# A change to a kernel

A Trainium2 kernel in raw Bass. Each change is traced through the code before it is run; then its result is given, and at the end why.

## The inputs

From the reference program:

~~~python
kernel_name = 'mk_recurrent_d2_jaxref_r8_3c6b36'
~~~

The reference program's inputs, by name, type and shape:

~~~text
L0_attn_x: float32 [4, 512, 256]
L0_attn_W_q: float32 [256, 256]
L0_attn_W_kv: float32 [256, 256]
L0_attn_W_o: float32 [256, 256]
L0_ffn_router_w: float32 [64, 256]
L0_ffn_w_gate: float32 [64, 256, 96]
L0_ffn_w_up: float32 [64, 256, 96]
L0_ffn_w_down: float32 [64, 96, 256]
L1_attn_norm_w: float32 [256]
L1_attn_wq: float32 [2048, 256]
L1_attn_wk: float32 [2048, 256]
L1_attn_wv: float32 [2048, 256]
L1_attn_wo: float32 [256, 2048]
L1_attn_qA: float32 [16, 256]
L1_attn_qB: float32 [2048, 16]
L1_attn_kA: float32 [16, 256]
L1_attn_kB: float32 [2048, 16]
L1_attn_vA: float32 [16, 256]
L1_attn_vB: float32 [2048, 16]
L1_attn_oA: float32 [16, 2048]
L1_attn_oB: float32 [256, 16]
L1_ffn_gate_w: float32 [16, 256]
L1_ffn_sgate_w: float32 [1, 256]
L1_ffn_w13: float32 [16, 352, 256]
L1_ffn_w2: float32 [16, 256, 176]
L1_ffn_shared_gate_up_w: float32 [1408, 256]
L1_ffn_shared_down_w: float32 [256, 704]
~~~

## The kernel

This version passes the check below. Parts that the changes do not touch are left out, as marked.

~~~python
from contextlib import ExitStack
import concourse.bass as bass
import numpy as np
from concourse import mybir
F32 = mybir.dt.float32
BF16 = mybir.dt.bfloat16
U32 = mybir.dt.uint32
I32 = mybir.dt.int32
ALU = mybir.AluOpType
ACT = mybir.ActivationFunctionType
AX = mybir.AxisListType
P = 128
T = 2048
NB, SEQ, D = 4, 512, 256
NT = T // P
TPB = SEQ // P
DC = D // P
# ... lines 18 to 26 left out
SCALE = DH ** -0.5
RMS_EPS = 1e-6
# ... lines 29 to 34 stand in the diff
    c = {}
    c["ident"] = np.eye(P)
    c["tri"] = (s[:, None] <= s[None, :])
    c["tri_strict"] = (s[:, None] < s[None, :])
    c["iota"] = np.tile(s[None, :], (P, 1))
    c["pid"] = s[:, None]
    c["tile_id"] = np.tile(np.arange(NT)[None, :], (P, 1))
# ... lines 42 to 48 left out
    back = f / 4 / np.sqrt(2)
# ... lines 50 to 61 left out
def build(nc, io, dbg):
    ctx = ExitStack()
    with ctx:
        def sb(name, shape, dt=F32):
            return ctx.enter_context(nc.sbuf_tensor(name, shape, dt))
        def sem(name):
            return ctx.enter_context(nc.semaphore(name))
        def dram(name, shape, dt=F32):
            return nc.dram_tensor(name, shape, dt, kind="ExternalOutput" if name in dbg else "Internal").ap()
# ... lines 71 to 76 stand in the diff
        tri = sb("tri", [P, P])
        ones = sb("ones", [P, P])
        zrow = sb("zrow", [1, 512])
        tri_bf = sb("tri_bf", [P, P], BF16)
        ones_bf = sb("ones_bf", [P, P], BF16)
        iota = sb("iota", [P, P])
        iota_bf = sb("iota_bf", [P, P], BF16)
        pid = sb("pid", [P, 1])
        tile_id = sb("tile_id", [P, NT])
        x_sb = sb("x_sb", [P, NT, D])
        s_sb = sb("s_sb", [P, NT, D])
        stat6 = sb("stat6", [P, NT, 6])
        st = sb("st", [P, 8, NT])
        rstd, nmr, rms, tmpa, tmpb, var = (st[:, k, :] for k in range(6))
# ... lines 91 to 95 left out
        wv_sb = sb("wv_sb", [P, DC, H1 * DH])
        wo_sb = sb("wo_sb", [P, H1, D])
        dest = sb("dest", [P, NT, K0], U32)
        w8 = sb("w8", [P, NT, K0])
        e8 = sb("e8", [P, NT, K0])
        pos8 = sb("pos8", [P, NT, K0])
# ... lines 102 to 108 stand in the diff
            def __init__(self):
                self.at = 0
# ... lines 111 to 125 left out
        ps = [ctx.enter_context(nc.psum_tensor(f"ps{k}", [P, 512], F32)) for k in range(8)]
# ... lines 127 to 129 left out
        def rest(eng, name):
            eng.sem_inc(turn[name], 1)
        def stage_end(eng, k):
            eng.drain().then_inc(stage, 1)
            eng.wait_ge(stage, 5 * (k + 1))
        CR = 2
        def done(eng, s, t, per=1, cr=CR):
            eng.wait_ge(s, (t + 1 + cr) * per)
        def free(eng, s, t, per=1, cr=CR):
            eng.wait_ge(s, (t + 1) * per)
        AHEAD = 4
        def upto(eng, s, k):
            eng.wait_ge(s, k + 1 + AHEAD)
        names = {}
        def loop_sem(name, by, per=1, cr=CR):
            s = sem(name)
            names.setdefault(by, []).append((s, per * cr))
            return s
        class Landed:
            def __init__(self, name, n=1, buffers=2):
                self.s = [loop_sem(f"{name}{u}", "sp", 16 * n, 1) for u in range(buffers)]
                self.n, self.buffers = n, buffers
            def done(self, eng, t, u):
                eng.wait_ge(self.s[u], 16 * self.n // self.buffers * (t - u) + 32 * self.n)
            def free(self, eng, t, u):
                eng.wait_ge(self.s[u], 16 * self.n // self.buffers * (t - u) + 16 * self.n)
# ... lines 156 to 196 left out
        yg_in = [sem(f"yg_in{u}") for u in range(2)]
        zeroed = sem("zeroed")
        mix_done = loop_sem("mix_done", "dve")
# ... lines 200 to 213 stand in the diff
        swap_rd = loop_sem("swap_rd", "act", 1, AHEAD)
        cos_rd = loop_sem("cos_rd", "dve", 1, AHEAD)
        sin_done = loop_sem("sin_done", "pool", 1, AHEAD)
        rope_done = loop_sem("rope_done", "dve", 1, AHEAD)
        v_ps = loop_sem("v_ps", "pe", 1, AHEAD)
        v_rd = loop_sem("v_rd", "act", 1, AHEAD)
        sc_ps = loop_sem("sc_ps", "pe", 1, AHEAD)
        sm_done = loop_sem("sm_done", "dve", 1, AHEAD)
        pe_done = loop_sem("pe_done", "act", 1, AHEAD)
        pn_done = loop_sem("pn_done", "pool", 1, AHEAD)
        rs_done = loop_sem("rs_done", "dve", 1, AHEAD)
        pt_ps = loop_sem("pt_ps", "pe", 1, AHEAD)
        pt_rd = loop_sem("pt_rd", "dve", 1, AHEAD)
        ot_ps = loop_sem("ot_ps", "pe", 1, AHEAD)
        ot_rd = loop_sem("ot_rd", "dve", 1, AHEAD)
# ... lines 229 to 242 stand in the diff
        RW = Region()
        w0_raw = RW.take(P, 3, DC, D)
        fwd = RW.take(P, DC, D)
        back = RW.take(P, DC, D)
# ... lines 247 to 295 left out
        R5 = Region()
        xn2 = R5.take(P, 2, D)
        hh2 = R5.take(P, 2, D)
        tr5 = R5.take(P, 2, 2, DC, P)
# ... lines 300 to 312 stand in the diff
        mask0 = R6.take(P, KW)
        mask1 = R6.take(P, KW)
        wqk = [R6.take(P, 2, DC, 512) for _ in range(2)]
# ... lines 316 to 327 left out
        oT = [R6.take(P, GH, SEQ) for _ in range(2)]
        R7 = Region()
# ... lines 330 to 341 stand in the diff
            with eng.Fori(0, NPAIR - 1) as i:
                body(i, False)
            body(NPAIR - 1, True)
        def flat(a):
            return a.rearrange("p a b -> p (a b)")
        def row(a):
            return a.rearrange("p a b -> p (a b)")
# ... lines 349 to 362 stand in the diff
        def _(sp):
            credit(sp, "sp")
            for t, name in ((ident, "ident"), (tri, "tri"), (iota, "iota"), (pid, "pid"), (tile_id, "tile_id")):
                sp.dma_start(t[:, :], io[name]).then_inc(consts_in, 16)
            for k, name in enumerate(("wq0", "wkv0", "wo0T")):
                sp.dma_start(w0_raw[:, k], io[name].rearrange("(c p) n -> p c n", p=P)).then_inc(w0_in, 16)
            sp.dma_start(fwd, io["fwd"].rearrange("(c p) n -> p c n", p=P)).then_inc(w0_in, 16)
# ... lines 370 to 374 left out
            for j, (wn, an, bn) in enumerate((("wqT", "qA", "qBT"), ("wkT", "kA", "kBT"), ("wvT", "vA", "vBT"))):
                dst = wqk_raw[:, j] if j < 2 else wv_sb[:, :, :]
# ... lines 377 to 410 left out
            stage_end(sp, 3)
            stage_end(sp, 4)
# ... lines 413 to 422 stand in the diff
                sp.dma_start(dst, io[name]).then_inc(tabs_in, 16)
# ... lines 424 to 428 left out
            with sp.Fori(1, NPAIR) as i:
                for gg in range(2):
                    upto(sp, proj_mm, 2 * GH * (2 * i + gg - 1) - 1)
                    load_group(2 * i + gg, 2 * (i % 2) + gg, i // 2, gg)
            stage_end(sp, 6)
# ... lines 434 to 452 stand in the diff
        def _(pe):
# ... lines 454 to 485 left out
            def front(t, u):
                done(pe, xn_ready, t)
                free(pe, xnT_rd, t)
                for c in range(DC):
                    last = pe.transpose(ps[u][:, c * P:(c + 1) * P], xn[:, u, c * P:(c + 1) * P], ident[:, :])
                last.then_inc(xnT_ps, 1)
                done(pe, xnT_rd, t)
                free(pe, pos_rd, t)
                for c in range(DC):
                    pe.matmul(ps[4 + u][:, 0:E0], xnT[:, u, c], rtT[:, c, :], start=(c == 0), stop=(c == DC - 1))
                for c in range(DC):
                    last = pe.matmul(ps[2 + u][:, :], xnT[:, u, c], wqkv0[:, c, :], start=(c == 0), stop=(c == DC - 1))
                last.then_inc(qkv_ps, 1)
            def back_(t, u):
                done(pe, ohe_ready, t)
                done(pe, lg_rd, t)
                for k in range(K0):
                    pe.matmul(ps[4 + u][:, E0:2 * E0], tri_bf[:, :], ohe[:, u, k], start=(k == 0), stop=(k == K0 - 1))
                for k in range(K0):
                    last = pe.matmul(ps[4 + u][:, 2 * E0:3 * E0], ones_bf[:, :], ohe[:, u, k], start=(k == 0), stop=(k == K0 - 1))
                last.then_inc(pos_ps, 1)
                done(pe, oh_ready, t)
                for k in range(K0):
                    last = pe.matmul(ps[6][:, 0:2 * PAIRS], ohlo[:, u, k], tab_rhs[:, u, k], start=False, stop=False,
                                     skip_group_check=True)
                last.then_inc(tab_mm, 1)
# ... lines 512 to 564 left out
            def front5(t, u):
                done(pe, xn2_ready, t)
                free(pe, tr5_rd, t)
                for k, a in ((0, hh2), (1, xn2)):
# ... lines 569 to 582 stand in the diff
                    upto(pe, swap_rd, 2 * h + s - 2)
# ... lines 584 to 656 left out
                        output(n, 2 * (i % 2) + gg, gg, 0 if last_pair and gg else 1)
# ... lines 658 to 693 stand in the diff
            for n in range(24):
# ... lines 695 to 697 left out
                nc.scalar.activation(a, a, ACT.Copy, scale=norm_w[:, m:m + 1]).then_inc(lora_scaled, 1)
# ... lines 699 to 701 left out
            def front(t, u):
                free(act, xnT_ps, t)
                xn_stored.free(act, t, u)
                nc.scalar.activation(xn[:, u], row(x_sb[:, bass.ds(t, 1), :]), ACT.Identity,
                                     bias=nmr[:, bass.ds(t, 1)], scale=rstd[:, bass.ds(t, 1)]).then_inc(xn_ready, 1)
                done(act, xnT_ps, t)
                free(act, qkv_ps, t)
                nc.scalar.activation(flat(xnT[:, u]), ps[u][:, 0:D], ACT.Copy).then_inc(xnT_rd, 1)
                done(act, qkv_ps, t)
                free(act, exp_done, t)
                free(act, oh_ready, t)
                nc.scalar.activation(lg[:, u], ps[4 + u][:, 0:E0], ACT.Copy).then_inc(lg_rd, 1)
                nc.scalar.activation(row(qkv[:, bass.ds(t, 1), :]), ps[2 + u][:, :], ACT.Copy).then_inc(qkv_rd, 1)
            def back_(t, u):
                done(act, top_ready, t)
                nc.scalar.activation(junk[:, u], lg[:, u], ACT.Exp, bias=negm[:, u], accum_out=zsum[:, bass.ds(t, 1)])
                nc.scalar.activation(row(e8[:, bass.ds(t, 1), :]), mx[:, u], ACT.Exp, bias=negm[:, u]).then_inc(exp_done, 1)
# ... lines 719 to 741 left out
            with act.Fori(0, NT // 2) as i:
                for u in range(2):
# ... lines 744 to 746 left out
                    nc.scalar.activation(g0[:, u], mix[:, u], ACT.Silu).then_inc(g_ready, 1)
            act.wait_ge(var_ready, 2)
            nc.scalar.activation(tmpa, var, ACT.Sqrt).then_inc(std_ready, 1)
# ... lines 750 to 774 stand in the diff
                    k = 2 * h + s
                    upto(act, cos_rd, k)
                    upto(act, rope_done, k - 2)
                    nc.scalar.activation(qk_s[0:64, s], ps[s][64:P, :], ACT.Copy)
                    nc.scalar.activation(qk_s[64:P, s], ps[s][0:64, :], ACT.Copy).then_inc(swap_rd, 1)
# ... lines 780 to 795 left out
            def pair(i, last_pair):
                for k in range(2 * GH):
# ... lines 798 to 802 left out
                    if not (last_pair and gg):
# ... lines 804 to 834 stand in the diff
                nc.vector.tensor_copy(wo0[:, m, :], ps[2 + m][:, 0:D])
            dve.wait_ge(lora_in, 16 * 13)
            for n in range(24):
# ... lines 838 to 840 left out
                nc.vector.scalar_tensor_tensor(a, ps[4 + n % 4][:, :], 1.0 / RANK, a, ALU.mult, ALU.add).then_inc(lora_add, 1)
# ... lines 842 to 989 left out
            nc.vector.tensor_scalar(tmpb, tmpb, RMS_EPS, None, ALU.add)
            dve.drain().then_inc(var_ready, 1)
# ... lines 992 to 1021 stand in the diff
                nc.vector.memset(pp[u][:, :, 0:P - WIN], 0.0)
            dve.wait_ge(tabs_in, 64)
            def cosine(h, s):
                upto(dve, proj_mm, 2 * h + s)
                upto(dve, rope_done, 2 * h + s - 2)
                nc.vector.tensor_tensor(qk_c[:, s], ps[s][:, :], cos, ALU.mult).then_inc(cos_rd, 1)
            def turned(h, u, s):
                upto(dve, sin_done, 2 * h + s)
                upto(dve, sc_ps, h - 2)
                dst = qr[:, u] if s == 0 else kr[:, u, WIN:WIN + SEQ]
# ... lines 1032 to 1057 left out
            def pair(i, last_pair):
                for k in range(2 * GH):
# ... lines 1060 to 1076 left out
                    if hh == GH - 1:
                        for half in range(2):
                            upto(dve, op_ps, 2 * n + half)
                            a = s_sb[:, bass.ds(i // 2 * TPB + 2 * half, 2), :]
                            nc.vector.tensor_tensor(a, ps[2 if half == 0 else 7][:, :].rearrange("p (a d) -> p a d", a=2), a, ALU.add)\
                                .then_inc(op_rd, 1)
# ... lines 1083 to 1104 stand in the diff
            stage_end(pool, 0)
            with pool.Fori(0, NT // 2) as i:
# ... lines 1107 to 1167 left out
            def pair(i, last_pair):
                for k in range(2 * GH):
# ... lines 1170 to 1172 left out
                    if not (last_pair and k >= 2 * GH - 2):
# ... lines 1174 to 1179 stand in the diff
    from concourse.bass_utils import run_bass_kernel_spmd
    a = {k: np.ascontiguousarray(v) for k, v in inputs.items()}
    E, I2, I = E1, 2 * F1, F1
    gu = a["L1_ffn_shared_gate_up_w"]
    shared = gu.reshape(2, NS, F1, D).transpose(1, 0, 2, 3).reshape(NS, 2 * F1, D)
    w13 = np.concatenate([a["L1_ffn_w13"], shared], 0)
# ... lines 1186 to 1200 left out
    io = {k: nc.dram_tensor(f"in_{k}", v.shape, F32, kind="ExternalInput").ap() for k, v in laid.items()}
# ... lines 1202 to 1205 left out
~~~

## The check

Each version is built for the chip and then run in the instruction-level simulator with its race detector on. The run must end, and the outputs must be finite and agree with the reference within bounds. A version can fail by a data race, a semaphore race, a deadlock, NaN or inf, wrong values, a read of memory that it has not written, or a refusal by the build. The simulator fills memory that was never written with NaN and refuses most reads of bytes that still belong to an earlier tile.

## Change 1, to the kernel above

~~~diff
--- before.py
+++ after.py
@@ -29,6 +29,8 @@
 E1, K1, F1, FS = 16, 4, 176, 704
 NS = FS // F1
 EA = E1 + NS
+XT = T * K1 // P + E1
+XSLOTS = XT * P
 KW = P + WIN
 def constants():
     s = np.arange(P)
@@ -71,6 +73,8 @@
         xn_d = dram("xn_d", (T, D))
         y0_d = dram("y0_d", (SLOTS, D))
         wqk_d = dram("wqk_d", (NG, P, 2, DC, 512))
+        xn2_d = dram("xn2_d", (T, D))
+        y1_d = dram("y1_d", (XSLOTS, D))
         hT_d = dram("hT_d", (NT, P, DC, P))
         xT_d = dram("xT_d", (NT, P, DC, P))
         ident = sb("ident", [P, P])
@@ -102,7 +106,11 @@
         zsum = sb("zsum", [P, NT])
         rz = sb("rz", [P, NT])
         idx0 = sb("idx0", [P, PAIRS], U32)
-        coef = sb("coef", [P, NT, EA])
+        dest1 = sb("dest1", [P, NT, K1], U32)
+        w4 = sb("w4", [P, NT, K1])
+        gate1 = sb("gate1", [P, NT])
+        idx1 = sb("idx1", [P, XT], U32)
+        etab = sb("etab", [1, XT], I32)
         ARENA = 98 * 256
         arena = sb("arena", [P, ARENA])
         class Region:
@@ -200,14 +208,15 @@
         g_ready = loop_sem("g_ready", "act")
         x1_done = loop_sem("x1_done", "dve")
         xn2_ready = loop_sem("xn2_ready", "act")
+        xn2_kept = loop_sem("xn2_kept", "dve")
+        xn2_out = Landed("xn2_out")
         tr5_ps = loop_sem("tr5_ps", "pe")
         tr5_rd = loop_sem("tr5_rd", "act")
         tr5_out = Landed("tr5_out", 2)
         lg5_ps = loop_sem("lg5_ps", "pe")
-        lg5_rd = loop_sem("lg5_rd", "act")
-        top5_ready = loop_sem("top5_ready", "dve")
-        exp5_done = loop_sem("exp5_done", "act")
-        rt5_done = loop_sem("rt5_done", "dve")
+        lg5_rd = loop_sem("lg5_rd", "dve")
+        chosen, counted, ranked, exp5_in, exp5_done, table_in, table_mm = (
+            sem(n) for n in ("chosen", "counted", "ranked", "exp5_in", "exp5_done", "table_in", "table_mm"))
         tabs_in = sem("tabs_in")
         h_in = Landed("h_in", 2)
         proj_mm = loop_sem("proj_mm", "pe", 1, AHEAD)
@@ -229,14 +238,29 @@
         op_ps = loop_sem("op_ps", "pe", 1, AHEAD)
         op_rd = loop_sem("op_rd", "dve", 1, AHEAD)
         w13_in = sem("w13_in")
-        xT_in = Landed("xT_in")
-        gu1_ps = loop_sem("gu1_ps", "pe")
-        sg1_ready = loop_sem("sg1_ready", "act")
-        h1_ready = loop_sem("h1_ready", "dve")
-        h1T_ps = loop_sem("h1T_ps", "pe")
-        h1T_rd = loop_sem("h1T_rd", "act")
-        dn_mm = loop_sem("dn_mm", "pe")
-        y1_ps = loop_sem("y1_ps", "pe", 1, 1)
+        ic7_ready = loop_sem("ic7_ready", "pool", 1, AHEAD)
+        xs_in = [sem(f"xs_in{u}") for u in range(4)]
+        xsT_ps = loop_sem("xsT_ps", "pe", 1, AHEAD)
+        xsT_rd = loop_sem("xsT_rd", "act", 1, AHEAD)
+        gu1_ps = loop_sem("gu1_ps", "pe", 1, AHEAD)
+        sg1_ready = loop_sem("sg1_ready", "act", 1, AHEAD)
+        h1_ready = loop_sem("h1_ready", "dve", 1, AHEAD)
+        h1T_ps = loop_sem("h1T_ps", "pe", 1, AHEAD)
+        h1T_rd = loop_sem("h1T_rd", "act", 1, AHEAD)
+        y1_ps = loop_sem("y1_ps", "pe", 1, AHEAD)
+        y1_rd = loop_sem("y1_rd", "dve", 1, AHEAD)
+        y1_out = Landed("y1_out", 1, 4)
+        xT_in = Landed("xT_in", 1, 4)
+        xT_used = loop_sem("xT_used", "pe", 1, AHEAD)
+        gus_ps = loop_sem("gus_ps", "pe", 1, AHEAD)
+        sgs_ready = loop_sem("sgs_ready", "act", 1, AHEAD)
+        hs_ready = loop_sem("hs_ready", "dve", 1, AHEAD)
+        hsT_ps = loop_sem("hsT_ps", "pe", 1, AHEAD)
+        hsT_rd = loop_sem("hsT_rd", "act", 1, AHEAD)
+        ys_ps = loop_sem("ys_ps", "pe", 1, AHEAD)
+        ic8_ready = loop_sem("ic8_ready", "pool")
+        yr_in = [sem(f"yr_in{u}") for u in range(2)]
+        sum_done = loop_sem("sum_done", "dve")
         g1_ready = loop_sem("g1_ready", "act")
         fin_ready = loop_sem("fin_ready", "dve")
         out_done = Landed("out_done")
@@ -300,13 +324,30 @@
         lg5 = R5.take(P, 2, E1 + 1)
         mx5 = R5.take(P, 2, 8)
         mi5 = R5.take(P, 2, 8, dt=U32)
-        idf5 = R5.take(P, 2, 8)
-        negm5 = R5.take(P, 2, 1)
-        ex5 = R5.take(P, 2, E1)
-        z5 = R5.take(P, 2, 2)
-        oh5 = R5.take(P, K1, E1)
-        mk5 = R5.take(P, E1)
-        sc5 = R5.take(P, 2, 2)
+        lgA = R5.take(P, NT, E1 + 1)
+        mxA = R5.take(P, NT, K1)
+        idA = R5.take(P, NT, K1)
+        exA = R5.take(P, NT, E1)
+        zA = R5.take(P, NT)
+        sgA = R5.take(P, NT)
+        ohA = R5.take(P, NT, K1, E1, dt=BF16)
+        mkA = R5.take(P, NT, E1, dt=BF16)
+        cnt = [R5.take(P, NT, E1) for _ in range(3)]
+        rank = R5.take(P, NT, E1)
+        ntl_i = R5.take(P, E1, dt=I32)
+        ntl = [R5.take(P, E1) for _ in range(3)]
+        prodA = R5.take(P, NT, K1, E1)
+        dstA = R5.take(P, NT * K1)
+        tileA = R5.take(P, NT * K1)
+        dstI = R5.take(P, NT * K1, dt=I32)
+        loA = R5.take(P, NT * K1, dt=I32)
+        hiA = R5.take(P, NT * K1, dt=I32)
+        ohloA = R5.take(P, NT * K1, P, dt=BF16)
+        ohhiA = R5.take(P, NT * K1, XT, dt=BF16)
+        tab5 = R5.take(P, NT * K1, 2 * XT, dt=BF16)
+        tab5f = R5.take(P, XT)
+        etmp = R5.take(1, XT, E1)
+        etf = R5.take(1, XT)
         R6 = Region()
         cos = R6.take(P, SEQ)
         sin = R6.take(P, SEQ)
@@ -330,12 +371,21 @@
         w13 = R7.take(P, DC, EA, 2 * F1)
         w2a = R7.take(P, EA, D)
         w2b = R7.take(F1 - P, EA, D)
-        xT = sb("xT", [P, 2, DC, P])
+        wv_flat = wv_sb[:, :, :].rearrange("p c n -> p (c n)")
+        wo_flat = wo_sb[:, :, :].rearrange("p h n -> p (h n)")
+        xs = wv_flat[:, 0:4 * D].rearrange("p (u d) -> p u d", u=4)
+        y1s = wv_flat[:, 4 * D:8 * D].rearrange("p (u d) -> p u d", u=4)
+        yr = wv_flat[:, 8 * D:16 * D].rearrange("p (u k d) -> p u k d", u=2, k=K1)
+        xsT = wo_flat[:, 0:4 * D].rearrange("p (u c n) -> p u c n", u=4, c=DC)
+        mix1 = wo_flat[:, 4 * D:6 * D].rearrange("p (u d) -> p u d", u=2)
+        h1T = wo_flat[:, 8 * D:10 * D].rearrange("p (u n) -> p u n", u=2)
+        g1 = wo_flat[:, 10 * D:12 * D].rearrange("p (u d) -> p u d", u=2)
+        fin = wo_flat[:, 6 * D:8 * D].rearrange("p (u d) -> p u d", u=2)
+        xT = wo_flat[:, 12 * D:16 * D].rearrange("p (u c n) -> p u c n", u=4, c=DC)
+        ic7 = sb("ic7", [P, 4], U32)
+        ic8 = sb("ic8", [P, 2, K1], U32)
         sg1 = sb("sg1", [P, 2, F1])
         h1 = sb("h1", [P, 2, F1])
-        h1T = sb("h1T", [P, 2, 2 * P])
-        g1 = sb("g1", [P, 2, D])
-        fin = sb("fin", [P, 2, D])
         block = ctx.enter_context(nc.Block())
         NPAIR = NB * NG // 2
         def by_pairs(eng, body):
@@ -349,14 +399,14 @@
         def credit(eng, name):
             for s, n in names.get(name, []):
                 eng.sem_inc(s, n)
-        def pipelined(front, back, eng):
+        def pipelined(front, back, eng, front_last=None):
             front(0, 0)
             with eng.Fori(0, NT // 2 - 1) as i:
                 front(2 * i + 1, 1)
                 back(2 * i, 0)
                 front(2 * i + 2, 0)
                 back(2 * i + 1, 1)
-            front(NT - 1, 1)
+            (front_last or front)(NT - 1, 1)
             back(NT - 2, 0)
             back(NT - 1, 1)
         @block.sync
@@ -413,10 +463,13 @@
             with sp.Fori(0, NT // 2) as i:
                 for u in range(2):
                     t = 2 * i + u
+                    done(sp, xn2_ready, t)
+                    sp.dma_start(xn2_d[bass.ds(t * P, P), :], xn2[:, u]).then_inc(xn2_out.s[u], 16)
                     done(sp, tr5_rd, t)
                     sp.dma_start(hT_d[bass.ds(t, 1)].rearrange("a p c n -> p (a c) n"), tr5[:, u, 0]).then_inc(tr5_out.s[u], 16)
                     sp.dma_start(xT_d[bass.ds(t, 1)].rearrange("a p c n -> p (a c) n"), tr5[:, u, 1]).then_inc(tr5_out.s[u], 16)
             for u in range(2):
+                xn2_out.done(sp, NT - 2 + u, u)
                 tr5_out.done(sp, NT - 2 + u, u)
             stage_end(sp, 5)
             for dst, name in ((cos, "cos"), (sin, "sin"), (mask0, "mask_first"), (mask1, "mask")):
@@ -434,19 +487,30 @@
             sp.dma_start(w13, io["w13T"].rearrange("(c p) e f -> p c e f", p=P)).then_inc(w13_in, 16)
             sp.dma_start(w2a, io["w2T"][:, 0:P, :].rearrange("e f d -> f e d")).then_inc(w13_in, 16)
             sp.dma_start(w2b, io["w2T"][:, P:F1, :].rearrange("e f d -> f e d")).then_inc(w13_in, 16)
-            for u in range(2):
-                sp.dma_start(xT[:, u], xT_d[u]).then_inc(xT_in.s[u], 16)
-            with sp.Fori(0, NT // 2 - 1) as i:
-                for u in range(2):
-                    t = 2 * i + u
-                    done(sp, y1_ps, t, 1, 1)
-                    sp.dma_start(xT[:, u], xT_d[bass.ds(t + 2, 1)].rearrange("a p c n -> p (a c) n")).then_inc(xT_in.s[u], 16)
-                    done(sp, fin_ready, t)
-                    sp.dma_start(io["out"][bass.ds(t * P, P), :], fin[:, u]).then_inc(out_done.s[u], 16)
-            for u in range(2):
-                t = NT - 2 + u
+            with sp.Fori(0, XT // 4) as i:
+                for u in range(4):
+                    j = 4 * i + u
+                    upto(sp, y1_rd, j)
+                    sp.dma_start(y1_d[bass.ds(j * P, P), :], y1s[:, u]).then_inc(y1_out.s[u], 16)
+            for u in range(4):
+                y1_out.done(sp, XT - 4 + u, u)
+            stage_end(sp, 7)
+            def load_xT(t, u):
+                upto(sp, xT_used, t - 4)
+                sp.dma_start(xT[:, u], xT_d[bass.ds(t, 1)].rearrange("a p c n -> p (a c) n")).then_inc(xT_in.s[u], 16)
+            def store_out(t, u):
                 done(sp, fin_ready, t)
-                sp.dma_start(io["out"][t * P:(t + 1) * P, :], fin[:, u]).then_inc(out_done.s[u], 16)
+                sp.dma_start(io["out"][bass.ds(t * P, P), :], fin[:, u]).then_inc(out_done.s[u], 16)
+            for t in range(3):
+                load_xT(t, t)
+            with sp.Fori(0, NT // 4 - 1) as i:
+                for k in range(4):
+                    load_xT(4 * i + k + 3, (k + 3) % 4)
+                    store_out(4 * i + k, k % 2)
+            for k in range(4):
+                if k == 0:
+                    load_xT(NT - 1, 3)
+                store_out(NT - 4 + k, k % 2)
             for u in range(2):
                 out_done.done(sp, NT - 2 + u, u)
         @block.tensor
@@ -569,14 +633,20 @@
                     for c in range(DC):
                         last = pe.transpose(ps[u][:, (2 * k + c) * P:(2 * k + c + 1) * P], a[:, u, c * P:(c + 1) * P], ident[:, :])
                 last.then_inc(tr5_ps, 1)
+            def back5(t, u):
                 done(pe, tr5_rd, t)
                 free(pe, lg5_rd, t)
                 for c in range(DC):
                     last = pe.matmul(ps[2 + u][:, 0:E1 + 1], tr5[:, u, 1, c], gtT[:, c, :], start=(c == 0), stop=(c == DC - 1))
                 last.then_inc(lg5_ps, 1)
-            with pe.Fori(0, NT // 2) as i:
-                for u in range(2):
-                    front5(2 * i + u, u)
+            pipelined(front5, back5, pe)
+            pe.wait_ge(chosen, 1)
+            pe.matmul(ps[4][:, 0:NT * E1], tri_bf[:, :], flat(mkA), start=True, stop=True)
+            pe.matmul(ps[5][:, 0:NT * E1], ones_bf[:, :], flat(mkA), start=True, stop=True).then_inc(counted, 1)
+            pe.wait_ge(table_in, 1)
+            for n in range(NT * K1):
+                last = pe.matmul(ps[6][:, 0:2 * XT], ohloA[:, n], tab5[:, n], start=(n == 0), stop=(n == NT * K1 - 1))
+            last.then_inc(table_mm, 1)
             stage_end(pe, 5)
             def project(h, gg, hh):
                 for s in range(2):
@@ -658,36 +728,80 @@
             by_pairs(pe, pair)
             stage_end(pe, 6)
             pe.wait_ge(w13_in, 48)
-            with pe.Fori(0, NT // 2) as i:
-                for u in range(2):
-                    t = 2 * i + u
+            def expert_of(j):
+                return pe.value_load(etab[0:1, bass.ds(j, 1)], min_val=0, max_val=E1 - 1)
+            def rows_in(i, j, u):
+                pe.wait_ge(xs_in[u], 16 * (i + 1))
+                upto(pe, xsT_rd, j - 2)
+                for c in range(DC):
+                    last = pe.transpose(ps[u % 2][:, c * P:(c + 1) * P], xs[:, u, c * P:(c + 1) * P], ident[:, :])
+                last.then_inc(xsT_ps, 1)
+            def up_proj(e, lhs, bank):
+                for c in range(DC):
+                    last = pe.matmul(ps[bank][:, 0:2 * F1], lhs[:, c], w13[:, c, bass.ds(e, 1), :].rearrange("p a f -> p (a f)"),
+                                     start=(c == 0), stop=(c == DC - 1))
+                return last
+            def turn_h(u):
+                pe.transpose(ps[4 + u][:, 0:P], h1[:, u, 0:P], ident[:, :])
+                return pe.transpose(ps[4 + u][0:F1 - P, P:2 * P], h1[:, u, P:F1], ident[:, :])
+            def down_proj(e, u, bank, start, stop):
+                pe.matmul(ps[bank][:, 0:D], h1T[:, u, 0:P], w2a[:, bass.ds(e, 1), :].rearrange("p a d -> p (a d)"),
+                          start=start, stop=False)
+                return pe.matmul(ps[bank][:, 0:D], h1T[0:F1 - P, u, P:2 * P],
+                                 w2b[:, bass.ds(e, 1), :].rearrange("p a d -> p (a d)"), start=False, stop=stop)
+            def routed_up(j, u):
+                e = expert_of(j)
+                upto(pe, xsT_rd, j)
+                upto(pe, h1_ready, j - 2)
+                up_proj(e, xsT[:, u], 2 + u % 2).then_inc(gu1_ps, 1)
+            def routed(i, k, last_tiles):
+                j = 4 * i + k
+                if not (last_tiles and k >= 2):
+                    rows_in(i + (k + 2) // 4, j + 2, (k + 2) % 4)
+                upto(pe, h1_ready, j)
+                upto(pe, h1T_rd, j - 2)
+                turn_h(k % 2).then_inc(h1T_ps, 1)
+                if not (last_tiles and k == 3):
+                    routed_up(j + 1, (k + 1) % 4)
+                e = expert_of(j)
+                upto(pe, h1T_rd, j)
+                upto(pe, y1_rd, j - 2)
+                down_proj(e, k % 2, 6 + k % 2, True, True).then_inc(y1_ps, 1)
+            rows_in(0, 0, 0)
+            rows_in(0, 1, 1)
+            routed_up(0, 0)
+            with pe.Fori(0, XT // 4 - 1) as i:
+                for k in range(4):
+                    routed(i, k, False)
+            for k in range(4):
+                routed(XT // 4 - 1, k, True)
+            stage_end(pe, 7)
+            def shared_up(t, q, u):
+                n = NS * t + q
+                if q == 0:
                     xT_in.done(pe, t, u)
-                    free(pe, fin_ready, t)
-                    pe.matmul(ps[6 + u][:, 0:D], zrow[:, 0:P], zrow[:, 0:D], start=True, stop=False, skip_group_check=True)
-                    with pe.Fori(0, EA // 2) as j:
-                        n = t * EA + 2 * j
-                        for v in range(2):
-                            e = 2 * j + v
-                            free(pe, h1_ready, n + v)
-                            for c in range(DC):
-                                last = pe.matmul(ps[v][:, 0:2 * F1], xT[:, u, c, :], w13[:, c, bass.ds(e, 1), :].rearrange("p a f -> p (a f)"),
-                                                 start=(c == 0), stop=(c == DC - 1))
-                            last.then_inc(gu1_ps, 1)
-                        for v in range(2):
-                            done(pe, h1_ready, n + v)
-                            free(pe, h1T_rd, n + v)
-                            pe.transpose(ps[2 + v][:, 0:P], h1[:, v, 0:P], ident[:, :])
-                            pe.transpose(ps[2 + v][0:F1 - P, P:2 * P], h1[:, v, P:F1], ident[:, :]).then_inc(h1T_ps, 1)
-                        for v in range(2):
-                            e = 2 * j + v
-                            done(pe, h1T_rd, n + v)
-                            pe.matmul(ps[6 + u][:, 0:D], h1T[:, v, 0:P], w2a[:, bass.ds(e, 1), :].rearrange("p a d -> p (a d)"),
-                                      start=False, stop=False, skip_group_check=True)
-                            pe.matmul(ps[6 + u][:, 0:D], h1T[0:F1 - P, v, P:2 * P],
-                                      w2b[:, bass.ds(e, 1), :].rearrange("p a d -> p (a d)"),
-                                      start=False, stop=False, skip_group_check=True).then_inc(dn_mm, 1)
-                    pe.matmul(ps[6 + u][:, 0:D], zrow[:, 0:P], zrow[:, 0:D], start=False, stop=True,
-                              skip_group_check=True).then_inc(y1_ps, 1)
+                upto(pe, hs_ready, n - 2)
+                up_proj(E1 + q, xT[:, u], 2 + q % 2).then_inc(gus_ps, 1)
+            def shared(t, u, last_tile):
+                for q in range(NS):
+                    n = NS * t + q
+                    if not (last_tile and q == NS - 1):
+                        shared_up(t + (q + 1) // NS, (q + 1) % NS, (u + (q + 1) // NS) % 4)
+                    upto(pe, hs_ready, n)
+                    upto(pe, hsT_rd, n - 2)
+                    turn_h(q % 2).then_inc(hsT_ps, 1)
+                    if q == NS - 1:
+                        pe.sem_inc(xT_used, 1)
+                    if q == 0:
+                        free(pe, sum_done, t)
+                    upto(pe, hsT_rd, n)
+                    down_proj(E1 + q, q % 2, 6 + u % 2, q == 0, q == NS - 1).then_inc(ys_ps, 1)
+            shared_up(0, 0, 0)
+            with pe.Fori(0, NT // 4 - 1) as i:
+                for k in range(4):
+                    shared(4 * i + k, k, False)
+            for k in range(4):
+                shared(NT - 4 + k, k, k == 3)
         @block.scalar
         def _(act):
             credit(act, "act")
@@ -750,25 +864,25 @@
             act.wait_ge(var_ready, 3)
             nc.scalar.activation(tmpb, tmpb, ACT.Sqrt).then_inc(std_ready, 1)
             stage_end(act, 4)
-            with act.Fori(0, NT // 2) as i:
-                for u in range(2):
-                    t = 2 * i + u
-                    free(act, tr5_ps, t)
-                    nc.scalar.activation(xn2[:, u], row(x_sb[:, bass.ds(t, 1), :]), ACT.Identity,
-                                         bias=nmr[:, bass.ds(t, 1)], scale=rstd[:, bass.ds(t, 1)])
-                    act.drain()
-                    nc.scalar.activation(hh2[:, u], xn2[:, u], ACT.Copy, scale=rms[:, bass.ds(t, 1)])
-                    nc.scalar.activation(row(s_sb[:, bass.ds(t, 1), :]), xn2[:, u], ACT.Copy).then_inc(xn2_ready, 1)
-                    done(act, tr5_ps, t)
-                    tr5_out.free(act, t, u)
-                    free(act, lg5_ps, t)
-                    nc.scalar.activation(tr5[:, u].rearrange("p a b c -> p (a b c)"), ps[u][:, :], ACT.Copy).then_inc(tr5_rd, 1)
-                    done(act, lg5_ps, t)
-                    free(act, rt5_done, t)
-                    nc.scalar.activation(lg5[:, u], ps[2 + u][:, 0:E1 + 1], ACT.Copy).then_inc(lg5_rd, 1)
-                    done(act, top5_ready, t)
-                    nc.scalar.activation(ex5[:, u], lg5[:, u, 0:E1], ACT.Exp, bias=negm5[:, u], accum_out=z5[:, u, 0:1])
-                    nc.scalar.activation(z5[:, u, 1:2], lg5[:, u, E1:E1 + 1], ACT.Exp, scale=-1.0).then_inc(exp5_done, 1)
+            def front(t, u):
+                free(act, tr5_ps, t)
+                free(act, xn2_kept, t)
+                xn2_out.free(act, t, u)
+                nc.scalar.activation(xn2[:, u], row(x_sb[:, bass.ds(t, 1), :]), ACT.Identity,
+                                     bias=nmr[:, bass.ds(t, 1)], scale=rstd[:, bass.ds(t, 1)])
+                act.drain()
+                nc.scalar.activation(hh2[:, u], xn2[:, u], ACT.Copy, scale=rms[:, bass.ds(t, 1)]).then_inc(xn2_ready, 1)
+            def back_(t, u):
+                done(act, tr5_ps, t)
+                tr5_out.free(act, t, u)
+                free(act, lg5_ps, t)
+                nc.scalar.activation(tr5[:, u].rearrange("p a b c -> p (a b c)"), ps[u][:, :], ACT.Copy).then_inc(tr5_rd, 1)
+            pipelined(front, back_, act)
+            act.wait_ge(exp5_in, 1)
+            nc.scalar.activation(flat(exA), flat(exA), ACT.Exp)
+            nc.scalar.activation(flat(w4[:, :, :]), flat(w4[:, :, :]), ACT.Exp)
+            nc.scalar.activation(sgA, lgA[:, :, E1], ACT.Exp, scale=-1.0)
+            act.drain().then_inc(exp5_done, 1)
             stage_end(act, 5)
             def swap(h):
                 for s in range(2):
@@ -804,31 +918,56 @@
                         value_out(n + 1, 1 - gg, hh)
             by_pairs(act, pair)
             stage_end(act, 6)
-            with act.Fori(0, NT // 2) as i:
-                for u in range(2):
-                    t = 2 * i + u
-                    with act.Fori(0, EA // 2) as j:
-                        n = t * EA + 2 * j
-                        for v in range(2):
-                            done(act, gu1_ps, n + v)
-                            free(act, h1_ready, n + v)
-                            nc.scalar.activation(sg1[:, v], ps[v][:, 0:F1], ACT.Silu).then_inc(sg1_ready, 1)
-                        for v in range(2):
-                            done(act, h1T_ps, n + v)
-                            free(act, dn_mm, n + v)
-                            nc.scalar.activation(h1T[:, v, 0:P], ps[2 + v][:, 0:P], ACT.Copy)
-                            nc.scalar.activation(h1T[0:F1 - P, v, P:2 * P], ps[2 + v][0:F1 - P, P:2 * P], ACT.Copy)
-                            act.drain().then_inc(h1T_rd, 1)
-                    done(act, y1_ps, t, 1, 1)
-                    free(act, fin_ready, t)
-                    nc.scalar.activation(g1[:, u], ps[6 + u][:, 0:D], ACT.Silu).then_inc(g1_ready, 1)
+            def evacuate(dst, src):
+                nc.scalar.activation(dst, src, ACT.Copy)
+            def rows_out(j, u):
+                upto(act, xsT_ps, j)
+                upto(act, gu1_ps, j - 4)
+                nc.scalar.activation(flat(xsT[:, u]), ps[u % 2][:, 0:D], ACT.Copy).then_inc(xsT_rd, 1)
+            def gate_out(s_in, s_free, s_out, j, u):
+                upto(act, s_in, j)
+                upto(act, s_free, j - 2)
+                nc.scalar.activation(sg1[:, u], ps[2 + u][:, 0:F1], ACT.Silu).then_inc(s_out, 1)
+            def h_out(s_in, s_free, s_out, j, u):
+                upto(act, s_in, j)
+                upto(act, s_free, j - 2)
+                nc.scalar.activation(h1T[:, u, 0:P], ps[4 + u][:, 0:P], ACT.Copy)
+                nc.scalar.activation(h1T[0:F1 - P, u, P:2 * P], ps[4 + u][0:F1 - P, P:2 * P], ACT.Copy)
+                act.drain().then_inc(s_out, 1)
+            def routed(i, k, last_tiles):
+                j = 4 * i + k
+                if not (last_tiles and k >= 2):
+                    rows_out(j + 2, (k + 2) % 4)
+                h_out(h1T_ps, y1_ps, h1T_rd, j, k % 2)
+                if not (last_tiles and k == 3):
+                    gate_out(gu1_ps, h1_ready, sg1_ready, j + 1, (k + 1) % 2)
+            rows_out(0, 0)
+            rows_out(1, 1)
+            gate_out(gu1_ps, h1_ready, sg1_ready, 0, 0)
+            with act.Fori(0, XT // 4 - 1) as i:
+                for k in range(4):
+                    routed(i, k, False)
+            for k in range(4):
+                routed(XT // 4 - 1, k, True)
+            stage_end(act, 7)
+            def shared(t, u, last_tile=False):
+                for q in range(NS):
+                    n = NS * t + q
+                    if not (last_tile and q == NS - 1):
+                        gate_out(gus_ps, hs_ready, sgs_ready, n + 1, (q + 1) % 2)
+                    h_out(hsT_ps, ys_ps, hsT_rd, n, q % 2)
+            def out_gate(t, u):
+                done(act, sum_done, t)
+                free(act, fin_ready, t)
+                nc.scalar.activation(g1[:, u], mix1[:, u], ACT.Silu).then_inc(g1_ready, 1)
+            gate_out(gus_ps, hs_ready, sgs_ready, 0, 0)
+            pipelined(shared, out_gate, act, lambda t, u: shared(t, u, True))
         @block.vector
         def _(dve):
             credit(dve, "dve")
             nc.vector.memset(ones[:, :], 1.0).then_inc(setup, 1)
             nc.vector.memset(zrow[:, :], 0.0).then_inc(setup, 1)
             nc.vector.memset(ones_bf[:, :], 1.0).then_inc(setup, 1)
-            nc.vector.memset(coef[:, :, :], 0.0)
             dve.wait_ge(w0_mm, 1)
             for m in range(DC):
                 nc.vector.tensor_copy(wqkv0[:, m, :], ps[m][:, :])
@@ -992,30 +1131,100 @@
             dve.wait_ge(std_ready, 3)
             nc.vector.reciprocal(rms, tmpb)
             stage_end(dve, 4)
-            with dve.Fori(0, NT // 2) as i:
-                for u in range(2):
-                    t = 2 * i + u
-                    done(dve, lg5_rd, t)
-                    free(dve, exp5_done, t)
-                    rest(dve, "dve")
-                    nc.vector.max(mx5[:, u], lg5[:, u, 0:E1])
+            def front5(t, u):
+                done(dve, xn2_ready, t)
+                nc.vector.tensor_copy(row(s_sb[:, bass.ds(t, 1), :]), xn2[:, u]).then_inc(xn2_kept, 1)
+            def back5(t, u):
+                done(dve, lg5_ps, t)
+                nc.vector.tensor_copy(lg5[:, u], ps[2 + u][:, 0:E1 + 1]).then_inc(lg5_rd, 1)
+                dve.drain()
+                nc.vector.max(mx5[:, u], lg5[:, u, 0:E1])
+                nc.vector.tensor_copy(row(lgA[:, bass.ds(t, 1), :]), lg5[:, u])
+                dve.drain()
+                nc.vector.max_index(mi5[:, u], mx5[:, u], lg5[:, u, 0:E1])
+                nc.vector.tensor_copy(row(mxA[:, bass.ds(t, 1), :]), mx5[:, u, 0:K1])
+                dve.drain()
+                nc.vector.tensor_copy(row(idA[:, bass.ds(t, 1), :]), mi5[:, u, 0:K1])
+            pipelined(front5, back5, dve)
+            dve.drain()
+            nc.vector.tensor_tensor(exA, lgA[:, :, 0:E1], mxA[:, :, 0:1].to_broadcast([P, NT, E1]), ALU.subtract)
+            nc.vector.tensor_tensor(w4[:, :, :], mxA, mxA[:, :, 0:1].to_broadcast([P, NT, K1]), ALU.subtract)
+            dve.drain().then_inc(exp5_in, 1)
+            for n in range(0, NT, 4):
+                nc.vector.tensor_tensor(ohA[:, n:n + 4].rearrange("p n k e -> p (n k) e"),
+                                        iota_bf[:, 0:E1].unsqueeze(1).to_broadcast([P, 4 * K1, E1]),
+                                        flat(idA[:, n:n + 4]).unsqueeze(2).to_broadcast([P, 4 * K1, E1]), ALU.is_equal)
+            dve.drain()
+            nc.vector.tensor_tensor(mkA, ohA[:, :, 0], ohA[:, :, 1], ALU.add)
+            nc.vector.tensor_tensor(rank, ohA[:, :, 2], ohA[:, :, 3], ALU.add)
+            dve.drain()
+            nc.vector.tensor_tensor(mkA, mkA, rank, ALU.add)
+            dve.drain().then_inc(chosen, 1)
+            dve.wait_ge(counted, 1)
+            nc.vector.tensor_copy(flat(rank), ps[4][:, 0:NT * E1])
+            nc.vector.tensor_copy(flat(cnt[0]), ps[5][:, 0:NT * E1])
+            def running(a, b, n, at):
+                step = 1
+                while step < n:
                     dve.drain()
-                    nc.vector.max_index(mi5[:, u], mx5[:, u], lg5[:, u, 0:E1])
-                    nc.vector.tensor_scalar(negm5[:, u], mx5[:, u, 0:1], -1.0, None, ALU.mult).then_inc(top5_ready, 1)
-                    dve.drain()
-                    nc.vector.tensor_copy(idf5[:, u], mi5[:, u])
-                    dve.drain()
-                    nc.vector.tensor_tensor(oh5, iota[:, 0:E1].unsqueeze(1).to_broadcast([P, K1, E1]),
-                                            idf5[:, u, 0:K1].unsqueeze(2).to_broadcast([P, K1, E1]), ALU.is_equal)
-                    dve.drain()
-                    nc.vector.tensor_reduce(mk5, oh5.rearrange("p k e -> p e k"), AX.X, ALU.add)
-                    done(dve, exp5_done, t)
-                    nc.vector.tensor_scalar(z5[:, u, 1:2], z5[:, u, 1:2], 1.0, None, ALU.add)
-                    dve.drain()
-                    nc.vector.reciprocal(sc5[:, u], z5[:, u])
-                    dve.drain()
-                    nc.vector.scalar_tensor_tensor(row(coef[:, bass.ds(t, 1), 0:E1]), ex5[:, u], sc5[:, u, 0:1], mk5, ALU.mult, ALU.mult)
-                    nc.vector.tensor_scalar(row(coef[:, bass.ds(t, 1), E1:EA]), ones[:, 0:NS], sc5[:, u, 1:2], None, ALU.mult).then_inc(rt5_done, 1)
+                    nc.vector.tensor_tensor(at(b, step, n), at(a, step, n), at(a, 0, n - step), ALU.add)
+                    nc.vector.tensor_copy(at(b, 0, step), at(a, 0, step))
+                    a, b, step = b, a, 2 * step
+                dve.drain()
+                return a
+            nc.vector.tensor_copy(cnt[2], cnt[0])
+            upto_tile = running(cnt[2], cnt[1], NT, lambda a, lo, hi: a[:, lo:hi])
+            nc.vector.tensor_scalar(ntl_i, upto_tile[:, NT - 1], float(P - 1), None, ALU.add)
+            dve.drain()
+            nc.vector.tensor_scalar(ntl_i, ntl_i, 7, None, ALU.arith_shift_right)
+            dve.drain()
+            nc.vector.tensor_copy(ntl[0], ntl_i)
+            nc.vector.tensor_copy(ntl[2], ntl_i)
+            upto_expert = running(ntl[2], ntl[1], E1, lambda a, lo, hi: a[:, lo:hi])
+            nc.vector.tensor_tensor(ntl[0], upto_expert, ntl[0], ALU.subtract)
+            nc.vector.tensor_tensor(rank, rank, upto_tile, ALU.add)
+            nc.vector.tensor_tensor(etmp, iota[0:1, 0:XT].unsqueeze(2).to_broadcast([1, XT, E1]),
+                                    upto_expert[0:1].unsqueeze(1).to_broadcast([1, XT, E1]), ALU.is_ge)
+            dve.drain()
+            nc.vector.tensor_reduce(etf, etmp, AX.X, ALU.add)
+            nc.vector.tensor_tensor(rank, rank, cnt[0], ALU.subtract)
+            nc.vector.tensor_scalar(ntl[0], ntl[0], float(P), None, ALU.mult)
+            dve.drain()
+            nc.vector.tensor_scalar(etab[:, :], etf, float(E1 - 1), None, ALU.min)
+            nc.vector.tensor_tensor(rank, rank, ntl[0].unsqueeze(1).to_broadcast([P, NT, E1]), ALU.add)
+            dve.drain()
+            for k in range(K1):
+                nc.vector.tensor_tensor(prodA[:, :, k], ohA[:, :, k], rank, ALU.mult)
+            dve.drain()
+            nc.vector.tensor_reduce(dstA, prodA.rearrange("p n k e -> p (n k) e"), AX.X, ALU.add)
+            dve.drain()
+            nc.vector.tensor_copy(flat(dest1[:, :, :]), dstA)
+            nc.vector.tensor_copy(dstI, dstA)
+            nc.vector.tensor_copy(tileA.rearrange("p (n k) -> p n k", k=K1), tile_id[:, :].unsqueeze(2).to_broadcast([P, NT, K1]))
+            dve.drain()
+            nc.vector.tensor_scalar(loA, dstI, P - 1, None, ALU.bitwise_and)
+            nc.vector.tensor_scalar(hiA, dstI, 7, None, ALU.arith_shift_right)
+            dve.drain()
+            nc.vector.tensor_tensor(ohloA, iota_bf[:, :].unsqueeze(1).to_broadcast([P, NT * K1, P]),
+                                    loA.unsqueeze(2).to_broadcast([P, NT * K1, P]), ALU.is_equal)
+            nc.vector.tensor_tensor(ohhiA, iota_bf[:, 0:XT].unsqueeze(1).to_broadcast([P, NT * K1, XT]),
+                                    hiA.unsqueeze(2).to_broadcast([P, NT * K1, XT]), ALU.is_equal)
+            dve.drain()
+            nc.vector.tensor_scalar(tab5[:, :, 0:XT], ohhiA, pid[:, 0:1], None, ALU.mult)
+            nc.vector.tensor_tensor(tab5[:, :, XT:2 * XT], ohhiA, tileA.unsqueeze(2).to_broadcast([P, NT * K1, XT]), ALU.mult)
+            dve.drain().then_inc(table_in, 1)
+            dve.wait_ge(exp5_done, 1)
+            nc.vector.tensor_reduce(zA, exA, AX.X, ALU.add)
+            nc.vector.tensor_scalar(sgA, sgA, 1.0, None, ALU.add)
+            dve.drain()
+            nc.vector.reciprocal(zA, zA)
+            nc.vector.reciprocal(gate1[:, :], sgA)
+            dve.drain()
+            nc.vector.tensor_tensor(w4[:, :, :], w4[:, :, :], zA.unsqueeze(2).to_broadcast([P, NT, K1]), ALU.mult)
+            dve.wait_ge(table_mm, 1)
+            nc.vector.tensor_copy(tab5f, ps[6][:, 0:XT])
+            dve.drain()
+            nc.vector.scalar_tensor_tensor(idx1[:, :], ps[6][:, XT:2 * XT], float(P), tab5f, ALU.mult, ALU.add)
             stage_end(dve, 5)
             nc.vector.memset(kr[:, :, 0:WIN], 0.0)
             for u in range(2):
@@ -1083,22 +1292,46 @@
                             dve.drain()
             by_pairs(dve, pair)
             stage_end(dve, 6)
-            with dve.Fori(0, NT // 2) as i:
-                for u in range(2):
-                    t = 2 * i + u
-                    with dve.Fori(0, EA // 2) as j:
-                        n = t * EA + 2 * j
-                        for v in range(2):
-                            done(dve, sg1_ready, n + v)
-                            free(dve, h1T_ps, n + v)
-                            nc.vector.scalar_tensor_tensor(h1[:, v], sg1[:, v],
-                                                           coef[:, bass.ds(t, 1), bass.ds(2 * j + v, 1)].rearrange("p a b -> p (a b)"),
-                                                           ps[v][:, F1:2 * F1], ALU.mult, ALU.mult).then_inc(h1_ready, 1)
-                    done(dve, g1_ready, t)
-                    out_done.free(dve, t, u)
-                    nc.vector.tensor_tensor(g1[:, u], g1[:, u], row(s_sb[:, bass.ds(t, 1), :]), ALU.mult)
+            def product(s_in, s_free, s_out, j, u):
+                upto(dve, s_in, j)
+                upto(dve, s_free, j - 2)
+                nc.vector.tensor_tensor(h1[:, u], sg1[:, u], ps[2 + u][:, F1:2 * F1], ALU.mult).then_inc(s_out, 1)
+            def routed(i, k, last_tiles):
+                j = 4 * i + k
+                if not (last_tiles and k == 3):
+                    product(sg1_ready, h1T_ps, h1_ready, j + 1, (k + 1) % 2)
+                upto(dve, y1_ps, j)
+                y1_out.free(dve, j, k)
+                nc.vector.tensor_copy(y1s[:, k], ps[6 + k % 2][:, 0:D]).then_inc(y1_rd, 1)
+            product(sg1_ready, h1T_ps, h1_ready, 0, 0)
+            with dve.Fori(0, XT // 4 - 1) as i:
+                for k in range(4):
+                    routed(i, k, False)
+            for k in range(4):
+                routed(XT // 4 - 1, k, True)
+            stage_end(dve, 7)
+            def shared(t, u, last_tile=False):
+                for q in range(NS):
+                    if not (last_tile and q == NS - 1):
+                        product(sgs_ready, hsT_ps, hs_ready, NS * t + q + 1, (q + 1) % 2)
+            def sum_up(t, u):
+                upto(dve, ys_ps, NS * t + NS - 1)
+                dve.wait_ge(yr_in[u], 16 * K1 // 2 * (t - u) + 16 * K1)
+                free(dve, g1_ready, t)
+                nc.vector.tensor_scalar(mix1[:, u], ps[6 + u][:, 0:D], gate1[:, bass.ds(t, 1)], None, ALU.mult)
+                for k in range(K1):
                     dve.drain()
-                    nc.vector.tensor_tensor(fin[:, u], row(x_sb[:, bass.ds(t, 1), :]), g1[:, u], ALU.add).then_inc(fin_ready, 1)
+                    last = nc.vector.scalar_tensor_tensor(mix1[:, u], yr[:, u, k],
+                                                          w4[:, bass.ds(t, 1), k:k + 1].rearrange("p a b -> p (a b)"), mix1[:, u],
+                                                          ALU.mult, ALU.add)
+                last.then_inc(sum_done, 1)
+                done(dve, g1_ready, t)
+                out_done.free(dve, t, u)
+                nc.vector.tensor_tensor(g1[:, u], g1[:, u], row(s_sb[:, bass.ds(t, 1), :]), ALU.mult)
+                dve.drain()
+                nc.vector.tensor_tensor(fin[:, u], row(x_sb[:, bass.ds(t, 1), :]), g1[:, u], ALU.add).then_inc(fin_ready, 1)
+            product(sgs_ready, hsT_ps, hs_ready, 0, 0)
+            pipelined(shared, sum_up, dve, lambda t, u: shared(t, u, True))
         @block.gpsimd
         def _(pool):
             credit(pool, "pool")
@@ -1174,6 +1407,26 @@
                         sine(h + 2)
             by_pairs(pool, pair)
             stage_end(pool, 6)
+            with pool.Fori(0, XT // 4) as i:
+                for u in range(4):
+                    j = 4 * i + u
+                    upto(pool, xsT_ps, j - 4)
+                    rest(pool, "pool")
+                    nc.gpsimd.tensor_copy(ic7[:, u:u + 1], idx1[:, bass.ds(j, 1)]).then_inc(ic7_ready, 1)
+                    upto(pool, ic7_ready, j)
+                    rest(pool, "pool")
+                    pool.indirect_dma_start(xs[:, u], None, xn2_d, bass.IndirectOffsetOnAxis(ap=ic7[:, u:u + 1], axis=0)).then_inc(xs_in[u], 16)
+            stage_end(pool, 7)
+            with pool.Fori(0, NT // 2) as i:
+                for u in range(2):
+                    t = 2 * i + u
+                    free(pool, sum_done, t)
+                    rest(pool, "pool")
+                    nc.gpsimd.tensor_copy(ic8[:, u], row(dest1[:, bass.ds(t, 1), :])).then_inc(ic8_ready, 1)
+                    done(pool, ic8_ready, t)
+                    rest(pool, "pool")
+                    for k in range(K1):
+                        pool.indirect_dma_start(yr[:, u, k], None, y1_d, bass.IndirectOffsetOnAxis(ap=ic8[:, u, k:k + 1], axis=0)).then_inc(yr_in[u], 16)
 DEBUG = ()
 def kernel(**inputs):
     import concourse.bacc as bacc
~~~

### Trace

1. Hunks in diff order.
   - Constants: XT = 2048*4/128 + 16 = 80, XSLOTS = 10240.
   - DRAM: xn2_d and y1_d.
   - SBUF: coef goes; dest1, w4, gate1, idx1 and etab arrive.
   - Semaphores: stage 5 gets xn2_kept, xn2_out, chosen, counted, ranked, exp5_in, exp5_done, table_in and table_mm. Stages 7 and 8 get new families.
   - R5 gains batched tables. Stage 7/8 buffers become views of wv_sb and wo_sb.
   - `pipelined` gains front_last.
   - SP stores xn2, y1s and fin, and loads xT.
   - PE: front5/back5 split, counts in ps[4] and ps[5], table in ps[6], then routed and shared experts.
   - ACT: batched Exp, then gates and evacuations.
   - DVE: routing tables (cnt, ntl, rank, idx1), routed products, final sum.
   - Pool: gathers of xn2_d and y1_d.

2. Does R5 fit? ARENA is 25088 words. With bf16 packed: xn2, hh2 and tr5 take 2048; lg5, mx5 and mi5 66; lgA 272; mxA and idA 128; exA 256; zA and sgA 32; ohA 512; mkA 128; cnt 768; rank 256; ntl_i and ntl 64; prodA 1024; five 64-word arrays 320; ohloA 4096; ohhiA 2560; tab5 5120; tab5f, etmp and etf 1440. The total is 19090, about 24 KB under the limit. How `take` packs a bf16 array is in left-out lines.

3. Stage 5 front and back. ACT writes xn2[:, u] after `free(act, xn2_kept, t)`, `free(act, tr5_ps, t)` and `xn2_out.free(act, t, u)`. DVE, PE and SP are the three readers. For t=2, the waits require tile 0's copy, transposes and store. DVE fills lg5 from ps[2+u] after `done(dve, lg5_ps, t)`, and PE reuses the bank after `free(pe, lg5_rd, t)`. A `dve.drain()` lies between lg5 and max, between max and max_index, and between max_index and the idA copy. These close.

4. Batched selection. `pipelined(front5, back5, dve)` is followed by `dve.drain()`, so lgA, mxA and idA are settled before exA and w4. exp5_in rises from a drain. ohA is drained before the additions, and the two halves (mkA and rank) are drained before their sum. `dve.drain().then_inc(chosen, 1)` covers mkA. PE then writes ps[4] and ps[5], each 256 fp32 columns inside one bank, and increments counted on the second matmul. The Trainium skill's TensorE page says matmuls complete in program order, so ps[4] is complete as well.

5. After `dve.wait_ge(counted, 1)` the next DVE instructions, in emitted order, are:
   - `nc.vector.tensor_copy(flat(rank), ps[4][:, 0:NT * E1])`
   - `nc.vector.tensor_copy(flat(cnt[0]), ps[5][:, 0:NT * E1])`
   - `nc.vector.tensor_copy(cnt[2], cnt[0])`

   The `def running` text between the last two emits nothing. The second copy writes 256 words per partition of cnt[0], and the third reads exactly those words. Does anything order them? Neither a drain nor a semaphore wait stands between; the first drain in `running` comes after the third copy has been issued. The Trainium skill's VectorE page states that the pipeline flush does not make a same-engine read after write safe: with no semaphore between consecutive operations, stale reads were measured. A drain or wait is therefore needed here and is absent. This is an unordered read after write, present on every schedule.

6. Could an earlier wait cover it? `counted` orders only PE's writes of ps[4] and ps[5] before the two PSUM copies. The rank copy precedes the producer, so it is not an intervening operation either. The pair stays open.

7. The rest of that block. For NT=16, `running` uses steps 1, 2, 4 and 8, drains before each, and ends with a drain on cnt[2]. ntl_i is drained after each of its writes. ntl[2] is read only after the drain inside the second call. rank gets the upto_tile addition, drain, cnt[0] subtraction, drain, base addition, drain. prodA, dstA, dstI, loA/hiA, one-hots and tab5 are each drained before use. zA and sgA are drained before reciprocal, and again before w4 is scaled. tab5f is drained before idx1. Only cnt[0] to cnt[2] lacks its fence.

8. Table matmul: 64 matmuls of [128,128] by [128,160] bf16 into ps[6][:, 0:160]. Values go up to 127 and 15, exact in bf16. start is at n=0, stop at n=63, and DVE reads after table_mm. Padding slots give index 0, a valid row.

9. Stage 7, XT//4 = 20 trips. Pool at j=4 waits for xsT_ps of j=0, so xs[:,0] and ic7 column 0 are free; the wait for j=0's transposes also implies its gather landed. PE waits xs_in[u] at 16*(i+1), with one DMA in flight per slot. At j=0 rows_in(0) and rows_in(1) precede routed_up(0). On the last trip k=2 and k=3 skip rows_in, and k=3 skips routed_up. ps[2+u] is rewritten after h1_ready of j-2, ps[4+u] after h1T_rd of j-2, and ps[6+u] after y1_rd of j-2. No cycle appears.

10. Stage 8. yr_in[u] needs 64 for t=0 and 128 for t=2. All four gathers of a tile must land, and Pool waits sum_done of t-2 before reusing the slot. `pe.sem_inc(xT_used, 1)` is a sequencer increment, which could run ahead of a matmul. However, `upto(pe, hs_ready, n)` just before it follows gus_ps of the tile's last up projection through ACT and DVE, so xT is already read. mix1 is drained before every accumulation.

11. Weighing: capacity, banks, gathers and counts close on the printed lines. The certain defect is the unfenced cnt[0] write followed by its read into cnt[2]. The race detector should meet it in stage 5, before any output value is compared. Expected outcome: a data race.

Verdict before the run: it fails with a data race (chance of passing: 7 in 100).

### Result

The version failed with a data race.

~~~text
RaceCondition: Single-core race (core 0)
READ(arena) without proper synchronization with prior op WRITE(arena) which is DVE instruction #870, but this READ is only synchronized with DVE instructions through #868.
Prior Instruction I-5122 : DVE TensorCopy out=[dt.float32@arena_set+3442:[[25088, 128], [1, 256]]] in=[dt.float32@ps5_set:[[512, 128], [1, 256]]] 
Current Instruction I-5123 : DVE TensorCopy out=[dt.float32@arena_set+3954:[[25088, 128], [1, 256]]] in=[dt.float32@arena_set+3442:[[25088, 128], [1, 256]]] 
~~~

## Trying a fix

Step 5 found it: the message's I-5122 (DVE #870) copies ps5 into the arena at +3442, which is `cnt[0]`; I-5123 reads those 256 columns into `cnt[2]`, synchronized only through #868. The repair needs a drain between these two copies.

~~~diff
--- before.py
+++ after.py
@@ -1173,4 +1173,5 @@
                 dve.drain()
                 return a
+            dve.drain()
             nc.vector.tensor_copy(cnt[2], cnt[0])
             upto_tile = running(cnt[2], cnt[1], NT, lambda a, lo, hi: a[:, lo:hi])
~~~

The drain completes the PSUM copy into `cnt[0]` before `cnt[2]` is filled from it, and the first drain in `running` already orders the later readers. It takes no space and changes no semaphore count. The other printed DVE chains have their drains. What remains is whatever the early stop hid: the values of the ranks, which rest on how left-out lines fill `tri_bf`, and the handshakes of stages 7 and 8. A pass is likely. Chance of passing: 79 in 100.

The patched version passed the check.

The run confirms that the drain closes the reported race, and that no other race, deadlock or wrong value shows in the simulator; the patched version was not run on a chip. The patch cures the fault and keeps the whole change. The repair does not need a drain in particular: a wait between the two copies, on a semaphore that the first one raises, would order them as well. The ranks and the handshakes of stages 7 and 8, left open in the forecast, passed too.

## Why change 1 failed

The deciding rule is the one on the Trainium skill's VectorE page that step 5 names. Nothing protected the pair before the change, because the change itself brought in both copies.

A `tensor_copy` of the tail of a tile just written was measured stale on trn2. That measured case read only the tail, while this copy reads the whole table; whether a chip would return stale counts here was not tried.

The trace in hindsight. The verdict before the run was right. Steps 5 and 6 decided it, and both hold. Step 2 left the bf16 packing to unseen lines; the message backs it up to `cnt[0]`: the takes before it, with bf16 halved, sum to 3442 words, the printed offset. The patched version's run shows no fault, in the simulator, in the gathers, counts and stage 7 and 8 handshakes of steps 8 to 10. Step 3 counts three readers of `xn2[:, u]`, but ACT is a fourth, since it makes `hh2` from it; that read is ordered as well, because PE's transposes wait for the `xn2_ready` that this activation raises.

To carry over. When a change adds a chain of DVE operations, list them in emitted order, skipping helper definitions, and look for a drain, or a wait that covers the write, between each write and the next instruction that reads it. A drain inside a helper comes too late to order the read made by a copy issued before the call.
